# A change to a kernel

A Trainium2 kernel in raw Bass. Each change is traced through the code before it is run; then its result is given, and at the end why.

## The inputs

From the reference program:

~~~python
kernel_name = 'mk_dlrm_tower_d1_rec_r8_5d1e10'
~~~

The reference program's inputs, by name, type and shape:

~~~text
r_bottom_output: float32 [2048, 128]
ids: int32 [2048, 26]
tbl_0: float32 [12500, 128]
tbl_1: float32 [1250, 128]
tbl_2: float32 [12500, 128]
tbl_3: float32 [1250, 128]
tbl_4: float32 [125000, 128]
tbl_5: float32 [12500, 128]
tbl_6: float32 [1000, 128]
tbl_7: float32 [1000, 128]
tbl_8: float32 [1000, 128]
tbl_9: float32 [1000, 128]
tbl_10: float32 [1000, 128]
tbl_11: float32 [12500, 128]
tbl_12: float32 [1000, 128]
tbl_13: float32 [12500, 128]
tbl_14: float32 [12500, 128]
tbl_15: float32 [12500, 128]
tbl_16: float32 [1000, 128]
tbl_17: float32 [1250, 128]
tbl_18: float32 [1250, 128]
tbl_19: float32 [1250, 128]
tbl_20: float32 [12500, 128]
tbl_21: float32 [1000, 128]
tbl_22: float32 [1000, 128]
tbl_23: float32 [1250, 128]
tbl_24: float32 [1250, 128]
tbl_25: float32 [1000, 128]
W_top1: float32 [479, 512]
b_top1: float32 [512]
W_top2: float32 [512, 256]
b_top2: float32 [256]
W_top3: float32 [256, 1]
~~~

## The kernel

This version passes the check below.

~~~python
import concourse.bass as bass
from concourse import mybir
from contextlib import ExitStack
TABLES = 26
F = TABLES + 1
D = 128
BATCH = 2048
N1, N2 = 512, 256
S, J = 4, 64
BLOCK = S * J
BLOCKS = BATCH // BLOCK
HALVES = BLOCK // 128
FW = 32
GW = F - 1
ONEHOT = [(6, 7), (8, 9), (10, 12)]
VP, VK = 125, 8
ROWS = [(0, 1), (2, 3), (4, 5), (11, 13), (14, 15), (16, 17), (18, 19), (20, 21), (22, 23), (24, 25)]
NO, NR = len(ONEHOT), len(ROWS)
GROUPS = [(g, 3) for g in range(1, 25, 3)] + [(25, 2)]
def group_columns():
    at, out = 0, []
    for g, n in GROUPS:
        out.append(at)
        at += n * (g + n - 1)
    return out, at
GROUP_AT, ZUSED = group_columns()
ZC = 3
ZW = ZC * 128
A_UNITS = [("onehot", 0), ("rows", 0), ("rows", 1), ("onehot", 1), ("bottom", 0), ("rows", 2), ("rows", 3),
           ("onehot", 2), ("rows", 4), ("rows", 5), ("rows", 6), ("rows", 7), ("rows", 8), ("rows", 9)]
C_UNITS = [("columns", q) for q in range(9)] + [("chunk", c) for c in range(ZC)] + \
          [("layer1", 0), ("layer1", 1), ("layer2", 0), ("layer3", 0)]
NA, NC = len(A_UNITS) // 2, len(C_UNITS) // 2
GSETS = 8
NG = GSETS // 2
STEPS = [("A", 0)] + [("C", 0), ("C", 1), ("C", 2), ("A", 1), ("C", 3), ("C", 4), ("C", 5), ("A", 2),
         ("C", 6), ("C", 7), ("C", 8), ("C", 9), ("C", 10), ("C", 11), ("A", 3), ("C", 12), ("C", 13),
         ("A", 4), ("A", 5), ("A", 6), ("C", 14), ("A", 7), ("C", 15)] + [("A", u) for u in range(8, 14)] + \
        [("B", k) for k in range(GSETS)]
def dlrm_tower(nc, bottom, ids, ids_by_table, tables, w1, b1, w2, b2, w3, identity, vocab, out):
    fp32, bf16, i32 = mybir.dt.float32, mybir.dt.bfloat16, mybir.dt.int32
    ALU = mybir.AluOpType
    ACT = mybir.ActivationFunctionType
    ctx = ExitStack()
    with ctx:
        def sb(name, shape, dt=fp32):
            return ctx.enter_context(nc.sbuf_tensor(name, shape, dt))
        def pb(name, shape):
            return ctx.enter_context(nc.psum_tensor(name, shape, fp32))
        def sem(name):
            return ctx.enter_context(nc.semaphore(name))
        idx = [sb(f"idx{i}", [128, HALVES, TABLES], i32) for i in range(2)]
        rows = sb("rows", [128, NR, 2, HALVES, D])
        bottom_rows = sb("bottom_rows", [128, HALVES, D])
        ids_bc = sb("ids_bc", [128, NO, 2, BLOCK], i32)
        onehot = sb("onehot", [128, NO, 2, VK, BLOCK], bf16)
        table_raw = sb("table_raw", [128, 2 * NO, VK * D])
        table_hi = sb("table_hi", [128, 2 * NO, VK * D], bf16)
        table_mid = sb("table_mid", [128, 2 * NO, VK * D], bf16)
        table_lo = sb("table_lo", [128, 2 * NO, VK * D], bf16)
        vocab_sb = sb("vocab_sb", [128, VK])
        ident = sb("ident", [128, 128])
        XT = sb("XT", [128, J, S, FW])
        bottom_T = sb("bottom_T", [128, BLOCK])
        gram = sb("gram", [128, J, GW])
        pairs = sb("pairs", [J, S, ZW])
        pairs_T = sb("pairs_T", [128, ZC, BLOCK])
        h1 = sb("h1", [128, N1 // 128, BLOCK])
        h2 = sb("h2", [128, N2 // 128, BLOCK])
        y = sb("y", [1, BATCH])
        w1_sb = sb("w1_sb", [128, N1 // 128, N1])
        w2_sb = sb("w2_sb", [128, N1 // 128, N2])
        w3_sb = sb("w3_sb", [128, N2 // 128])
        b1_sb = sb("b1_sb", [128, N1 // 128])
        b2_sb = sb("b2_sb", [128, N2 // 128])
        psA = [pb(f"psA{i}", [128, 512]) for i in range(2)]
        psG = [pb(f"psG{i}", [128, 2, 512]) for i in range(2)]
        psC = [pb(f"psC{i}", [128, 512]) for i in range(2)]
        idx_ready = [sem(f"idx_ready{i}") for i in range(2)]
        rows_ready = [sem(f"rows_ready{p}") for p in range(NR)]
        bottom_ready = sem("bottom_ready")
        ids_ready = [sem(f"ids_ready{i}") for i in range(NO)]
        onehot_made = sem("onehot_made")
        table_ready = [sem(f"table_ready{i}") for i in range(2 * NO)]
        hi_made = sem("hi_made")
        rest_made = sem("rest_made")
        mid_made = sem("mid_made")
        table_split = sem("table_split")
        consts_ready = sem("consts_ready")
        vocab_ready = sem("vocab_ready")
        weights_ready = sem("weights_ready")
        pads_set = sem("pads_set")
        a_full = [sem(f"a_full{i}") for i in range(2)]
        a_done = [sem(f"a_done{i}") for i in range(2)]
        g_full = [sem(f"g_full{i}") for i in range(2)]
        g_done = [sem(f"g_done{i}") for i in range(2)]
        c_full = [sem(f"c_full{i}") for i in range(2)]
        c_done = [sem(f"c_done{i}") for i in range(2)]
        out_done = sem("out_done")
        XT_by_feature = XT[:, :, :, :].rearrange("p j s f -> p f s j")
        def features(kind, n):
            if kind == "bottom":
                return 0, 0, 1
            a, b = (ONEHOT if kind == "onehot" else ROWS)[n]
            return a + 1, b + 1, b - a
        def unit_count(kind, n, m):
            u = A_UNITS.index((kind, n))
            return u % 2, m * NA + (u // 2 + 1)
        def a_signal(kind, n, m):
            bank, count = unit_count(kind, n, m)
            return a_full[bank], count
        def as_register(engine, count):
            return count if isinstance(count, int) else engine.to_reg(count)
        block = ctx.enter_context(nc.Block())
        @block.sync
        def _(sp):
            def load_idx(m, at, parity):
                sp.dma_start(idx[parity][:, :, :], ids[bass.ds(at, BLOCK), :].rearrange(
                    "(h p) f -> p h f", p=128)).then_inc(idx_ready[parity], 16)
            def load_bottom(at):
                sp.dma_start(bottom_rows[:, :, :], bottom[bass.ds(at, BLOCK), :].rearrange(
                    "(h p) d -> p h d", p=128)).then_inc(bottom_ready, 16)
            def load_ids(i, at):
                a, b = ONEHOT[i]
                sp.dma_start(ids_bc[:, i, :, :], ids_by_table[a:b + 1:b - a, bass.ds(at, BLOCK)]
                             .partition_broadcast(128)).then_inc(ids_ready[i], 16)
            for m in range(2):
                load_idx(m, m * BLOCK, m)
            sp.dma_start(vocab_sb[0:VP, :], vocab).then_inc(vocab_ready, 16)
            for n, t in enumerate(t for pair in ONEHOT for t in pair):
                src = tables[t].rearrange("(p k) d -> p (k d)", k=VK)
                sp.dma_start(table_raw[0:112, n, :], src[0:112, :]).then_inc(table_ready[n], 16)
                sp.dma_start(table_raw[112:VP, n, :], src[112:VP, :]).then_inc(table_ready[n], 16)
                if n < NO:
                    load_ids(n, 0)
            sp.dma_start(ident[:, :], identity).then_inc(consts_ready, 16)
            load_bottom(0)
            sp.dma_start(w1_sb[:, :, :], w1.rearrange("(t p) n -> p t n", p=128)).then_inc(weights_ready, 16)
            sp.dma_start(w2_sb[:, :, :], w2.rearrange("(t p) n -> p t n", p=128)).then_inc(weights_ready, 16)
            sp.dma_start(w3_sb[:, :], w3).then_inc(weights_ready, 16)
            sp.dma_start(b1_sb[:, :], b1).then_inc(weights_ready, 16)
            sp.dma_start(b2_sb[:, :], b2).then_inc(weights_ready, 16)
            for i in range(2):
                sp.wait_ge(onehot_made, i + 1)
                load_ids(i, BLOCK)
            def refill(m, parity, more=2):
                if more >= 1:
                    sp.wait_ge(onehot_made, m * NO + 3)
                    load_ids(2, (m + 1) * BLOCK)
                    sp.wait_ge(*a_signal("bottom", 0, m))
                    load_bottom((m + 1) * BLOCK)
                if more >= 2:
                    for i in range(2):
                        sp.wait_ge(onehot_made, m * NO + 4 + i)
                        load_ids(i, (m + 2) * BLOCK)
                    sp.wait_ge(rows_ready[NR - 1], (m + 1) * 64)
                    load_idx(m + 2, (m + 2) * BLOCK, parity)
            with sp.Fori(0, BLOCKS // 2 - 1) as i:
                refill(i * 2, 0)
                refill(i * 2 + 1, 1)
            refill(BLOCKS - 2, 0, 1)
            sp.wait_ge(c_done[1], BLOCKS * NC)
            sp.dma_start(out.rearrange("b o -> o b"), y[0:1, :]).then_inc(out_done, 16)
            sp.wait_ge(out_done, 16)
        @block.gpsimd
        def _(pool):
            def gather_block(m, parity, visit, reuse=True):
                pool.wait_ge(idx_ready[parity], (visit + 1) * 16)
                for p, pair in enumerate(ROWS):
                    if reuse:
                        bank, count = unit_count("rows", p, m - 1)
                        count = as_register(pool, count)
                        pool.wait_ge(idx_ready[parity], 16)
                        pool.wait_ge(a_full[bank], count)
                    for n, t in enumerate(pair):
                        for h in range(HALVES):
                            nc.gpsimd.indirect_dma_start(
                                rows[:, p, n, h, :], None, tables[t],
                                bass.IndirectOffsetOnAxis(ap=idx[parity][:, h, t:t + 1], axis=0),
                            ).then_inc(rows_ready[p], 16)
            gather_block(0, 0, 0, reuse=False)
            gather_block(1, 1, 0)
            with pool.Fori(1, BLOCKS // 2) as i:
                gather_block(i * 2, 0, i)
                gather_block(i * 2 + 1, 1, i)
        @block.tensor
        def _(pe):
            def phase_a(u, m, first):
                kind, n = A_UNITS[u]
                bank = psA[u % 2]
                if not first or u >= 2:
                    pe.wait_ge(a_done[u % 2], m * NA + u // 2)
                if kind == "onehot":
                    if first:
                        pe.wait_ge(table_split, 2 * n + 2)
                    pe.wait_ge(onehot_made, m * NO + n + 1)
                    for i in range(2):
                        parts = [x for k in range(VK) for x in ((table_hi, k), (table_mid, k), (table_lo, k))]
                        for q, (part, k) in enumerate(parts):
                            last = nc.tensor.matmul(bank[:, i * BLOCK:(i + 1) * BLOCK],
                                                    part[0:VP, 2 * n + i, k * D:(k + 1) * D],
                                                    onehot[0:VP, n, i, k, :],
                                                    start=(q == 0), stop=(q == len(parts) - 1))
                    last.then_inc(a_full[u % 2], 1)
                elif kind == "bottom":
                    if first:
                        pe.wait_ge(consts_ready, 16)
                    pe.wait_ge(bottom_ready, (m + 1) * 16)
                    for h in range(HALVES):
                        last = nc.tensor.transpose(bank[:, h * 128:(h + 1) * 128], bottom_rows[:, h, :], ident[:, :])
                    last.then_inc(a_full[u % 2], 1)
                else:
                    if first:
                        pe.wait_ge(consts_ready, 16)
                    pe.wait_ge(rows_ready[n], (m + 1) * 64)
                    for i in range(2):
                        for h in range(HALVES):
                            last = nc.tensor.transpose(bank[:, (i * HALVES + h) * 128:(i * HALVES + h + 1) * 128],
                                                       rows[:, n, i, h, :], ident[:, :])
                    last.then_inc(a_full[u % 2], 1)
            def phase_b(k, m, first):
                if k == 0:
                    for i in range(2):
                        pe.wait_ge(a_done[i], (m + 1) * NA)
                    if first:
                        pe.wait_ge(pads_set, 1)
                if not first or k >= 2:
                    pe.wait_ge(g_done[k % 2], m * NG + k // 2)
                for i in range(8):
                    last = nc.tensor.matmul(psG[k % 2][:, i // 4, (i % 4) * S * GW:(i % 4 + 1) * S * GW],
                                            XT[:, 8 * k + i, :, :].rearrange("p s f -> p (s f)"), XT[:, 8 * k + i, :, 1:F],
                                            start=True, stop=True)
                last.then_inc(g_full[k % 2], 1)
            def phase_c(u, m, first):
                kind, n = C_UNITS[u]
                bank = psC[u % 2]
                bank_free = as_register(pe, m * NC + u // 2)
                if kind == "columns":
                    grams_there = as_register(pe, (m + 1) * NG)
                    pe.wait_ge(consts_ready, 16)
                    if n == 0:
                        for i in range(2):
                            pe.wait_ge(g_done[i], grams_there)
                elif kind == "chunk":
                    columns_there = [as_register(pe, m * NC + 5 - i) for i in range(2)]
                    pe.wait_ge(pads_set, 1)
                    if n == 0:
                        for i in range(2):
                            pe.wait_ge(c_done[i], columns_there[i])
                if not first or u >= 2:
                    pe.wait_ge(c_done[u % 2], bank_free)
                if kind == "columns":
                    g0, count = GROUPS[n]
                    for i in range(count):
                        last = nc.tensor.transpose(bank[0:J, i * 128:(i + 1) * 128], gram[:, :, g0 - 1 + i], ident[:, :])
                elif kind == "chunk":
                    for s in range(S):
                        last = nc.tensor.transpose(bank[:, s * J:(s + 1) * J], pairs[:, s, n * 128:(n + 1) * 128],
                                                   ident[0:J, 0:J])
                elif kind == "layer1":
                    if n == 0:
                        if first:
                            pe.wait_ge(weights_ready, 5 * 16)
                        pe.wait_ge(c_done[0], m * NC + 6)
                        pe.wait_ge(c_done[1], m * NC + 6)
                    for i in range(2):
                        for t in range(ZC + 1):
                            last = nc.tensor.matmul(bank[:, i * BLOCK:(i + 1) * BLOCK],
                                                    w1_sb[:, t, (2 * n + i) * 128:(2 * n + i + 1) * 128],
                                                    pairs_T[:, t, :] if t < ZC else bottom_T[:, :],
                                                    start=(t == 0), stop=(t == ZC))
                elif kind == "layer2":
                    pe.wait_ge(c_done[0], m * NC + 7)
                    pe.wait_ge(c_done[1], m * NC + 7)
                    for i in range(2):
                        for t in range(N1 // 128):
                            last = nc.tensor.matmul(bank[:, i * BLOCK:(i + 1) * BLOCK],
                                                    w2_sb[:, t, i * 128:(i + 1) * 128], h1[:, t, :],
                                                    start=(t == 0), stop=(t == N1 // 128 - 1))
                else:
                    pe.wait_ge(c_done[0], m * NC + 8)
                    for t in range(N2 // 128):
                        last = nc.tensor.matmul(bank[0:1, 0:BLOCK], w3_sb[:, t:t + 1], h2[:, t, :],
                                                start=(t == 0), stop=(t == N2 // 128 - 1))
                last.then_inc(c_full[u % 2], 1)
            def block_steps(m, first=False, second=False):
                for phase, u in STEPS:
                    if phase == "A":
                        phase_a(u, m, first)
                    elif phase == "B":
                        phase_b(u, m, first)
                    elif not first:
                        phase_c(u, m - 1, second)
            block_steps(0, first=True)
            block_steps(1, second=True)
            with pe.Fori(2, BLOCKS) as m:
                block_steps(m)
            for u in range(len(C_UNITS)):
                phase_c(u, BLOCKS - 1, False)
        def gram_views(k, s):
            lanes = slice(FW * s, FW * (s + 1))
            src = psG[k % 2][lanes, :, 0:4 * S * GW].rearrange("p b (j s g) -> p b j s g", s=S, g=GW)[:, :, :, s, :]
            dst = gram[lanes, 8 * k:8 * k + 8, :].rearrange("p (b j) g -> p b j g", b=2)
            return dst, src
        def pair_views(n):
            g0, count = GROUPS[n]
            width = g0 + count - 1
            src = psC[n % 2][0:J, 0:count * 128].rearrange("p (g s f) -> p g s f", s=S, f=FW)[:, :, :, 0:width]
            dst = pairs[:, :, GROUP_AT[n]:GROUP_AT[n] + count * width].rearrange("p s (g f) -> p g s f", g=count)
            return dst, src
        def xt_views(u):
            a, b, step = features(*A_UNITS[u])
            count = 1 if a == b else 2
            src = psA[u % 2][:, 0:count * BLOCK].rearrange("p (f s j) -> p f s j", s=S, j=J)
            return XT_by_feature[:, a:b + 1:step, :, :], src
        @block.vector
        def _(dve):
            nc.vector.memset(XT[:, :, :, F:], 0.0)
            nc.vector.memset(pairs[:, :, ZUSED:], 0.0).then_inc(pads_set, 1)
            def make_onehot(i, m, first=False):
                dve.wait_ge(ids_ready[i], (m + 1) * 16)
                if not first:
                    dve.wait_ge(*a_signal("onehot", i, m - 1))
                for n in range(2):
                    for k in range(VK):
                        last = nc.vector.tensor_scalar(onehot[0:VP, i, n, k, :], ids_bc[0:VP, i, n, :],
                                                       vocab_sb[0:VP, k:k + 1], None, ALU.is_equal)
                last.then_inc(onehot_made, 1)
            def split_table(n):
                dve.wait_ge(hi_made, n + 1)
                nc.vector.tensor_tensor(table_raw[0:VP, n, :], table_raw[0:VP, n, :], table_hi[0:VP, n, :],
                                        ALU.subtract).then_inc(rest_made, 1)
                dve.wait_ge(mid_made, n + 1)
                nc.vector.tensor_tensor(table_lo[0:VP, n, :], table_raw[0:VP, n, :], table_mid[0:VP, n, :],
                                        ALU.subtract).then_inc(table_split, 1)
            for n in range(2):
                split_table(n)
            dve.wait_ge(vocab_ready, 16)
            make_onehot(0, 0, first=True)
            for n in range(2, 2 * NO):
                split_table(n)
            make_onehot(1, 0, first=True)
            def phase_a(u, m):
                dve.wait_ge(a_full[0], m * NA + u // 2 + 1)
                dst, src = xt_views(u)
                if A_UNITS[u][0] == "bottom":
                    nc.vector.tensor_copy(bottom_T[:, :], psA[0][:, 0:BLOCK])
                nc.vector.tensor_copy(dst, src).then_inc(a_done[0], 1)
            def phase_b(k, m):
                dve.wait_ge(g_full[0], m * NG + k // 2 + 1)
                for s in range(S):
                    dst, src = gram_views(k, s)
                    last = nc.vector.tensor_copy(dst, src)
                last.then_inc(g_done[0], 1)
            def phase_c(u, m):
                kind, n = C_UNITS[u]
                dve.wait_ge(c_full[0], m * NC + u // 2 + 1)
                if kind == "columns":
                    dst, src = pair_views(n)
                    last = nc.vector.tensor_copy(dst, src)
                elif kind == "chunk":
                    last = nc.vector.tensor_copy(pairs_T[:, n, :], psC[0][:, 0:BLOCK])
                else:
                    h, bias = (h1, b1_sb) if kind == "layer1" else (h2, b2_sb)
                    for i in range(2):
                        last = nc.vector.tensor_scalar(h[:, 2 * n + i, :], psC[0][:, i * BLOCK:(i + 1) * BLOCK],
                                                       bias[:, 2 * n + i:2 * n + i + 1], 0.0, ALU.add, ALU.max)
                last.then_inc(c_done[0], 1)
            def block_steps(m, first=False, second=False, final=False):
                if second:
                    dve.wait_ge(weights_ready, 5 * 16)
                for phase, u in STEPS:
                    if phase == "A":
                        kind, n = A_UNITS[u]
                        if kind == "onehot":
                            if n == 0:
                                make_onehot(2, m, first)
                            elif not final:
                                make_onehot(n - 1, m + 1)
                        if u % 2 == 0:
                            phase_a(u, m)
                    elif phase == "B":
                        if u % 2 == 0:
                            phase_b(u, m)
                    elif not first and u % 2 == 0:
                        phase_c(u, m - 1)
            block_steps(0, first=True)
            block_steps(1, second=True)
            with dve.Fori(2, BLOCKS - 1) as m:
                block_steps(m)
            block_steps(BLOCKS - 1, final=True)
            for u in range(0, len(C_UNITS), 2):
                phase_c(u, BLOCKS - 1)
        @block.scalar
        def _(act):
            for n in range(2 * NO):
                act.wait_ge(table_ready[n], 32)
                nc.scalar.copy(table_hi[0:VP, n, :], table_raw[0:VP, n, :]).then_inc(hi_made, 1)
                act.wait_ge(rest_made, n + 1)
                nc.scalar.copy(table_mid[0:VP, n, :], table_raw[0:VP, n, :]).then_inc(mid_made, 1)
            def phase_a(u, m):
                act.wait_ge(a_full[1], m * NA + u // 2 + 1)
                dst, src = xt_views(u)
                nc.scalar.copy(dst, src).then_inc(a_done[1], 1)
            def phase_b(k, m):
                act.wait_ge(g_full[1], m * NG + k // 2 + 1)
                for s in range(S):
                    dst, src = gram_views(k, s)
                    last = nc.scalar.copy(dst, src)
                last.then_inc(g_done[1], 1)
            def phase_c(u, m):
                kind, n = C_UNITS[u]
                act.wait_ge(c_full[1], m * NC + u // 2 + 1)
                if kind == "columns":
                    dst, src = pair_views(n)
                    last = nc.scalar.copy(dst, src)
                elif kind == "chunk":
                    last = nc.scalar.copy(pairs_T[:, n, :], psC[1][:, 0:BLOCK])
                elif kind == "layer1":
                    for i in range(2):
                        last = nc.scalar.activation(h1[:, 2 * n + i, :], psC[1][:, i * BLOCK:(i + 1) * BLOCK],
                                                    ACT.Relu, bias=b1_sb[:, 2 * n + i:2 * n + i + 1])
                else:
                    last = nc.scalar.copy(y[0:1, bass.ds(m * BLOCK, BLOCK)], psC[1][0:1, 0:BLOCK])
                last.then_inc(c_done[1], 1)
            def block_steps(m, first=False, second=False):
                if second:
                    act.wait_ge(weights_ready, 5 * 16)
                for phase, u in STEPS:
                    if u % 2 == 1:
                        if phase == "A":
                            phase_a(u, m)
                        elif phase == "B":
                            phase_b(u, m)
                        elif not first:
                            phase_c(u, m - 1)
            block_steps(0, first=True)
            block_steps(1, second=True)
            with act.Fori(2, BLOCKS) as m:
                block_steps(m)
            for u in range(1, len(C_UNITS), 2):
                phase_c(u, BLOCKS - 1)
def w1_rows():
    rows = [-1] * ZW
    for (g0, count), at in zip(GROUPS, GROUP_AT):
        width = g0 + count - 1
        for i in range(count):
            for f in range(g0 + i):
                rows[at + i * width + f] = f * F - f * (f + 1) // 2 + (g0 + i - f - 1)
    pairs = F * (F - 1) // 2
    return rows + list(range(pairs, pairs + D))
def kernel(**inputs):
    import numpy as np
    import concourse.bacc as bacc
    from concourse.bass_utils import run_bass_kernel_spmd as run
    nc = bacc.Bacc("TRN2", target_bir_lowering=False, num_devices=1)
    src = np.array(w1_rows())
    w1 = np.zeros((ZW + D, N1), inputs["W_top1"].dtype)
    w1[src >= 0] = np.asarray(inputs["W_top1"])[src[src >= 0]]
    arrays = {
        "bottom": inputs["r_bottom_output"],
        "ids": inputs["ids"],
        "ids_by_table": np.asarray(inputs["ids"]).T,
        **{f"tbl_{t}": inputs[f"tbl_{t}"] for t in range(TABLES)},
        "w1": w1,
        "b1": np.asarray(inputs["b_top1"]).reshape(N1 // 128, 128).T,
        "w2": inputs["W_top2"],
        "b2": np.asarray(inputs["b_top2"]).reshape(N2 // 128, 128).T,
        "w3": np.asarray(inputs["W_top3"]).reshape(N2 // 128, 128).T,
        "identity": np.eye(128, dtype=np.float32),
        "vocab": np.arange(VP * VK, dtype=np.float32).reshape(VP, VK),
    }
    arrays = {f"in_{k}": np.ascontiguousarray(a) for k, a in arrays.items()}
    aps = {k[3:]: nc.dram_tensor(k, a.shape, mybir.dt.from_np(a.dtype), kind="ExternalInput").ap()
           for k, a in arrays.items()}
    out = nc.dram_tensor("out_y", (BATCH, 1), mybir.dt.float32, kind="ExternalOutput").ap()
    dlrm_tower(nc, aps["bottom"], aps["ids"], aps["ids_by_table"], [aps[f"tbl_{t}"] for t in range(TABLES)],
               aps["w1"], aps["b1"], aps["w2"], aps["b2"], aps["w3"], aps["identity"], aps["vocab"], out)
    return run(nc, [arrays], core_ids=[0]).results[0]["out_y"]
~~~

## The check

Each version is built for the chip and then run in the instruction-level simulator with its race detector on. The run must end, and the outputs must be finite and agree with the reference within bounds. A version can fail by a data race, a semaphore race, a deadlock, NaN or inf, wrong values, a read of memory that it has not written, or a refusal by the build. The simulator fills memory that was never written with NaN and refuses most reads of bytes that still belong to an earlier tile.

## Change 1, to the kernel above

~~~diff
--- before.py
+++ after.py
@@ -12,8 +12,9 @@
 HALVES = BLOCK // 128
 FW = 32
 GW = F - 1
-ONEHOT = [(6, 7), (8, 9), (10, 12)]
+ONEHOT = [6, 7, 8, 9, 10, 12]
 VP, VK = 125, 8
+RING = 3
 ROWS = [(0, 1), (2, 3), (4, 5), (11, 13), (14, 15), (16, 17), (18, 19), (20, 21), (22, 23), (24, 25)]
 NO, NR = len(ONEHOT), len(ROWS)
 GROUPS = [(g, 3) for g in range(1, 25, 3)] + [(25, 2)]
@@ -26,19 +27,21 @@
 GROUP_AT, ZUSED = group_columns()
 ZC = 3
 ZW = ZC * 128
-A_UNITS = [("onehot", 0), ("rows", 0), ("rows", 1), ("onehot", 1), ("bottom", 0), ("rows", 2), ("rows", 3),
-           ("onehot", 2), ("rows", 4), ("rows", 5), ("rows", 6), ("rows", 7), ("rows", 8), ("rows", 9)]
+A_UNITS = [[("onehot", 0), ("onehot", 1), ("bottom", 0), ("onehot", 2)], [("rows", p) for p in range(NR)]]
+NA = [len(units) for units in A_UNITS]
 C_UNITS = [("columns", q) for q in range(9)] + [("chunk", c) for c in range(ZC)] + \
           [("layer1", 0), ("layer1", 1), ("layer2", 0), ("layer3", 0)]
-NA, NC = len(A_UNITS) // 2, len(C_UNITS) // 2
+NC = len(C_UNITS) // 2
 GSETS = 8
-NG = GSETS // 2
-STEPS = [("A", 0)] + [("C", 0), ("C", 1), ("C", 2), ("A", 1), ("C", 3), ("C", 4), ("C", 5), ("A", 2),
-         ("C", 6), ("C", 7), ("C", 8), ("C", 9), ("C", 10), ("C", 11), ("A", 3), ("C", 12), ("C", 13),
-         ("A", 4), ("A", 5), ("A", 6), ("C", 14), ("A", 7), ("C", 15)] + [("A", u) for u in range(8, 14)] + \
-        [("B", k) for k in range(GSETS)]
+STEPS = [("onehot", 0), ("C", 0), ("C", 1), ("rows", 0), ("C", 2), ("C", 3), ("onehot", 1), ("C", 4), ("C", 5),
+         ("rows", 1), ("C", 6), ("C", 7), ("onehot", 2), ("C", 8), ("rows", 2), ("C", 9),
+         ("C", 10), ("C", 11), ("rows", 3), ("C", 12), ("rows", 4), ("C", 13), ("onehot", 3), ("rows", 5),
+         ("bottom", 0), ("C", 14), ("rows", 6), ("rows", 7), ("onehot", 4), ("rows", 8), ("onehot", 5), ("rows", 9),
+         ("C", 15)] + [("B", k) for k in range(GSETS)]
+MAKE = {("C", 12): [(3, 0), (4, 0)], ("C", 14): [(5, 0), (0, 1)], ("B", 0): [(1, 1)], ("B", 4): [(2, 1)]}
+NOT_MADE_AHEAD = 3
 def dlrm_tower(nc, bottom, ids, ids_by_table, tables, w1, b1, w2, b2, w3, identity, vocab, out):
-    fp32, bf16, i32 = mybir.dt.float32, mybir.dt.bfloat16, mybir.dt.int32
+    fp32, fp32r, i32 = mybir.dt.float32, mybir.dt.float32r, mybir.dt.int32
     ALU = mybir.AluOpType
     ACT = mybir.ActivationFunctionType
     ctx = ExitStack()
@@ -52,12 +55,11 @@
         idx = [sb(f"idx{i}", [128, HALVES, TABLES], i32) for i in range(2)]
         rows = sb("rows", [128, NR, 2, HALVES, D])
         bottom_rows = sb("bottom_rows", [128, HALVES, D])
-        ids_bc = sb("ids_bc", [128, NO, 2, BLOCK], i32)
-        onehot = sb("onehot", [128, NO, 2, VK, BLOCK], bf16)
-        table_raw = sb("table_raw", [128, 2 * NO, VK * D])
-        table_hi = sb("table_hi", [128, 2 * NO, VK * D], bf16)
-        table_mid = sb("table_mid", [128, 2 * NO, VK * D], bf16)
-        table_lo = sb("table_lo", [128, 2 * NO, VK * D], bf16)
+        ids_bc = sb("ids_bc", [128, NO, BLOCK], i32)
+        onehot = sb("onehot", [128, RING, VK, BLOCK], fp32r)
+        table_raw = sb("table_raw", [128, 2, VK * D])
+        table_hi = sb("table_hi", [128, NO, VK * D], fp32r)
+        table_lo = sb("table_lo", [128, NO, VK * D], fp32r)
         vocab_sb = sb("vocab_sb", [128, VK])
         ident = sb("ident", [128, 128])
         XT = sb("XT", [128, J, S, FW])
@@ -79,12 +81,11 @@
         idx_ready = [sem(f"idx_ready{i}") for i in range(2)]
         rows_ready = [sem(f"rows_ready{p}") for p in range(NR)]
         bottom_ready = sem("bottom_ready")
+        onehot_used = sem("onehot_used")
         ids_ready = [sem(f"ids_ready{i}") for i in range(NO)]
         onehot_made = sem("onehot_made")
-        table_ready = [sem(f"table_ready{i}") for i in range(2 * NO)]
+        table_ready = [sem(f"table_ready{i}") for i in range(2)]
         hi_made = sem("hi_made")
-        rest_made = sem("rest_made")
-        mid_made = sem("mid_made")
         table_split = sem("table_split")
         consts_ready = sem("consts_ready")
         vocab_ready = sem("vocab_ready")
@@ -92,23 +93,20 @@
         pads_set = sem("pads_set")
         a_full = [sem(f"a_full{i}") for i in range(2)]
         a_done = [sem(f"a_done{i}") for i in range(2)]
-        g_full = [sem(f"g_full{i}") for i in range(2)]
-        g_done = [sem(f"g_done{i}") for i in range(2)]
+        g_full = sem("g_full")
+        g_done = [sem(f"g_done{e}") for e in ("vector", "scalar")]
         c_full = [sem(f"c_full{i}") for i in range(2)]
         c_done = [sem(f"c_done{i}") for i in range(2)]
         out_done = sem("out_done")
         XT_by_feature = XT[:, :, :, :].rearrange("p j s f -> p f s j")
-        def features(kind, n):
+        def xt_views(kind, n):
             if kind == "bottom":
-                return 0, 0, 1
-            a, b = (ONEHOT if kind == "onehot" else ROWS)[n]
-            return a + 1, b + 1, b - a
-        def unit_count(kind, n, m):
-            u = A_UNITS.index((kind, n))
-            return u % 2, m * NA + (u // 2 + 1)
-        def a_signal(kind, n, m):
-            bank, count = unit_count(kind, n, m)
-            return a_full[bank], count
+                return XT_by_feature[:, 0:1, :, :], psA[0][:, 0:BLOCK].rearrange("p (f s j) -> p f s j", s=S, j=J)
+            a, b = ROWS[n] if kind == "rows" else ONEHOT[2 * n:2 * n + 2]
+            src = psA[kind == "rows"][:, 0:2 * BLOCK].rearrange("p (f s j) -> p f s j", s=S, j=J)
+            return XT_by_feature[:, a + 1:b + 2:b - a, :, :], src
+        def a_count(bank, unit, m):
+            return m * NA[bank] + (A_UNITS[bank].index(unit) + 1)
         def as_register(engine, count):
             return count if isinstance(count, int) else engine.to_reg(count)
         block = ctx.enter_context(nc.Block())
@@ -121,37 +119,38 @@
                 sp.dma_start(bottom_rows[:, :, :], bottom[bass.ds(at, BLOCK), :].rearrange(
                     "(h p) d -> p h d", p=128)).then_inc(bottom_ready, 16)
             def load_ids(i, at):
-                a, b = ONEHOT[i]
-                sp.dma_start(ids_bc[:, i, :, :], ids_by_table[a:b + 1:b - a, bass.ds(at, BLOCK)]
+                sp.dma_start(ids_bc[:, i, :], ids_by_table[ONEHOT[i]:ONEHOT[i] + 1, bass.ds(at, BLOCK)]
                              .partition_broadcast(128)).then_inc(ids_ready[i], 16)
             for m in range(2):
                 load_idx(m, m * BLOCK, m)
             sp.dma_start(vocab_sb[0:VP, :], vocab).then_inc(vocab_ready, 16)
-            for n, t in enumerate(t for pair in ONEHOT for t in pair):
-                src = tables[t].rearrange("(p k) d -> p (k d)", k=VK)
-                sp.dma_start(table_raw[0:112, n, :], src[0:112, :]).then_inc(table_ready[n], 16)
-                sp.dma_start(table_raw[112:VP, n, :], src[112:VP, :]).then_inc(table_ready[n], 16)
-                if n < NO:
-                    load_ids(n, 0)
+            for i in range(NO):
+                load_ids(i, 0)
             sp.dma_start(ident[:, :], identity).then_inc(consts_ready, 16)
             load_bottom(0)
+            for n, t in enumerate(ONEHOT):
+                src = tables[t].rearrange("(p k) d -> p (k d)", k=VK)
+                if n >= 2:
+                    sp.wait_ge(table_split, n - 1)
+                sp.dma_start(table_raw[0:112, n % 2, :], src[0:112, :]).then_inc(table_ready[n % 2], 16)
+                sp.dma_start(table_raw[112:VP, n % 2, :], src[112:VP, :]).then_inc(table_ready[n % 2], 16)
             sp.dma_start(w1_sb[:, :, :], w1.rearrange("(t p) n -> p t n", p=128)).then_inc(weights_ready, 16)
             sp.dma_start(w2_sb[:, :, :], w2.rearrange("(t p) n -> p t n", p=128)).then_inc(weights_ready, 16)
             sp.dma_start(w3_sb[:, :], w3).then_inc(weights_ready, 16)
             sp.dma_start(b1_sb[:, :], b1).then_inc(weights_ready, 16)
             sp.dma_start(b2_sb[:, :], b2).then_inc(weights_ready, 16)
-            for i in range(2):
+            for i in range(NOT_MADE_AHEAD):
                 sp.wait_ge(onehot_made, i + 1)
                 load_ids(i, BLOCK)
             def refill(m, parity, more=2):
-                if more >= 1:
-                    sp.wait_ge(onehot_made, m * NO + 3)
-                    load_ids(2, (m + 1) * BLOCK)
-                    sp.wait_ge(*a_signal("bottom", 0, m))
-                    load_bottom((m + 1) * BLOCK)
+                sp.wait_ge(a_full[0], a_count(0, ("bottom", 0), m))
+                load_bottom((m + 1) * BLOCK)
+                for i in range(NOT_MADE_AHEAD, NO):
+                    sp.wait_ge(onehot_made, m * NO + i + 1)
+                    load_ids(i, (m + 1) * BLOCK)
                 if more >= 2:
-                    for i in range(2):
-                        sp.wait_ge(onehot_made, m * NO + 4 + i)
+                    for i in range(NOT_MADE_AHEAD):
+                        sp.wait_ge(onehot_made, (m + 1) * NO + i + 1)
                         load_ids(i, (m + 2) * BLOCK)
                     sp.wait_ge(rows_ready[NR - 1], (m + 1) * 64)
                     load_idx(m + 2, (m + 2) * BLOCK, parity)
@@ -168,10 +167,9 @@
                 pool.wait_ge(idx_ready[parity], (visit + 1) * 16)
                 for p, pair in enumerate(ROWS):
                     if reuse:
-                        bank, count = unit_count("rows", p, m - 1)
-                        count = as_register(pool, count)
+                        count = as_register(pool, a_count(1, ("rows", p), m - 1))
                         pool.wait_ge(idx_ready[parity], 16)
-                        pool.wait_ge(a_full[bank], count)
+                        pool.wait_ge(a_full[1], count)
                     for n, t in enumerate(pair):
                         for h in range(HALVES):
                             nc.gpsimd.indirect_dma_start(
@@ -185,58 +183,60 @@
                 gather_block(i * 2 + 1, 1, i)
         @block.tensor
         def _(pe):
-            def phase_a(u, m, first):
-                kind, n = A_UNITS[u]
-                bank = psA[u % 2]
-                if not first or u >= 2:
-                    pe.wait_ge(a_done[u % 2], m * NA + u // 2)
-                if kind == "onehot":
-                    if first:
-                        pe.wait_ge(table_split, 2 * n + 2)
-                    pe.wait_ge(onehot_made, m * NO + n + 1)
-                    for i in range(2):
-                        parts = [x for k in range(VK) for x in ((table_hi, k), (table_mid, k), (table_lo, k))]
-                        for q, (part, k) in enumerate(parts):
-                            last = nc.tensor.matmul(bank[:, i * BLOCK:(i + 1) * BLOCK],
-                                                    part[0:VP, 2 * n + i, k * D:(k + 1) * D],
-                                                    onehot[0:VP, n, i, k, :],
-                                                    start=(q == 0), stop=(q == len(parts) - 1))
-                    last.then_inc(a_full[u % 2], 1)
-                elif kind == "bottom":
-                    if first:
-                        pe.wait_ge(consts_ready, 16)
-                    pe.wait_ge(bottom_ready, (m + 1) * 16)
+            def onehot_table(t, m, first):
+                if t % 2 == 0 and not (first and t == 0):
+                    pe.wait_ge(a_done[0], a_count(0, ("onehot", t // 2), m) - 1)
+                if first:
+                    pe.wait_ge(table_split, t + 1)
+                pe.wait_ge(onehot_made, m * NO + t + 1)
+                parts = [(part, k) for k in range(VK) for part in (table_hi, table_lo)]
+                for q, (part, k) in enumerate(parts):
+                    last = nc.tensor.matmul(psA[0][:, t % 2 * BLOCK:(t % 2 + 1) * BLOCK],
+                                            part[0:VP, t, k * D:(k + 1) * D], onehot[0:VP, t % RING, k, :],
+                                            start=(q == 0), stop=(q == len(parts) - 1))
+                if t % 2 == 1:
+                    last.then_inc(a_full[0], 1)
+                else:
+                    last.then_inc(onehot_used, 1)
+            def bottom_output(m, first):
+                pe.wait_ge(a_done[0], a_count(0, ("bottom", 0), m) - 1)
+                if first:
+                    pe.wait_ge(consts_ready, 16)
+                pe.wait_ge(bottom_ready, (m + 1) * 16)
+                for h in range(HALVES):
+                    last = nc.tensor.transpose(psA[0][:, h * 128:(h + 1) * 128], bottom_rows[:, h, :], ident[:, :])
+                last.then_inc(a_full[0], 1)
+            def gathered_rows(p, m, first):
+                if not (first and p == 0):
+                    pe.wait_ge(a_done[1], a_count(1, ("rows", p), m) - 1)
+                if first:
+                    pe.wait_ge(consts_ready, 16)
+                pe.wait_ge(rows_ready[p], (m + 1) * 64)
+                for i in range(2):
                     for h in range(HALVES):
-                        last = nc.tensor.transpose(bank[:, h * 128:(h + 1) * 128], bottom_rows[:, h, :], ident[:, :])
-                    last.then_inc(a_full[u % 2], 1)
-                else:
-                    if first:
-                        pe.wait_ge(consts_ready, 16)
-                    pe.wait_ge(rows_ready[n], (m + 1) * 64)
-                    for i in range(2):
-                        for h in range(HALVES):
-                            last = nc.tensor.transpose(bank[:, (i * HALVES + h) * 128:(i * HALVES + h + 1) * 128],
-                                                       rows[:, n, i, h, :], ident[:, :])
-                    last.then_inc(a_full[u % 2], 1)
+                        last = nc.tensor.transpose(psA[1][:, (i * HALVES + h) * 128:(i * HALVES + h + 1) * 128],
+                                                   rows[:, p, i, h, :], ident[:, :])
+                last.then_inc(a_full[1], 1)
             def phase_b(k, m, first):
                 if k == 0:
                     for i in range(2):
-                        pe.wait_ge(a_done[i], (m + 1) * NA)
+                        pe.wait_ge(a_done[i], (m + 1) * NA[i])
                     if first:
                         pe.wait_ge(pads_set, 1)
                 if not first or k >= 2:
-                    pe.wait_ge(g_done[k % 2], m * NG + k // 2)
+                    for e in range(2):
+                        pe.wait_ge(g_done[e], m * GSETS + k - 1)
                 for i in range(8):
                     last = nc.tensor.matmul(psG[k % 2][:, i // 4, (i % 4) * S * GW:(i % 4 + 1) * S * GW],
                                             XT[:, 8 * k + i, :, :].rearrange("p s f -> p (s f)"), XT[:, 8 * k + i, :, 1:F],
                                             start=True, stop=True)
-                last.then_inc(g_full[k % 2], 1)
+                last.then_inc(g_full, 1)
             def phase_c(u, m, first):
                 kind, n = C_UNITS[u]
                 bank = psC[u % 2]
                 bank_free = as_register(pe, m * NC + u // 2)
                 if kind == "columns":
-                    grams_there = as_register(pe, (m + 1) * NG)
+                    grams_there = as_register(pe, (m + 1) * GSETS)
                     pe.wait_ge(consts_ready, 16)
                     if n == 0:
                         for i in range(2):
@@ -284,13 +284,17 @@
                                                 start=(t == 0), stop=(t == N2 // 128 - 1))
                 last.then_inc(c_full[u % 2], 1)
             def block_steps(m, first=False, second=False):
-                for phase, u in STEPS:
-                    if phase == "A":
-                        phase_a(u, m, first)
-                    elif phase == "B":
-                        phase_b(u, m, first)
+                for step, n in STEPS:
+                    if step == "onehot":
+                        onehot_table(n, m, first)
+                    elif step == "rows":
+                        gathered_rows(n, m, first)
+                    elif step == "bottom":
+                        bottom_output(m, first)
+                    elif step == "B":
+                        phase_b(n, m, first)
                     elif not first:
-                        phase_c(u, m - 1, second)
+                        phase_c(n, m - 1, second)
             block_steps(0, first=True)
             block_steps(1, second=True)
             with pe.Fori(2, BLOCKS) as m:
@@ -308,47 +312,41 @@
             src = psC[n % 2][0:J, 0:count * 128].rearrange("p (g s f) -> p g s f", s=S, f=FW)[:, :, :, 0:width]
             dst = pairs[:, :, GROUP_AT[n]:GROUP_AT[n] + count * width].rearrange("p s (g f) -> p g s f", g=count)
             return dst, src
-        def xt_views(u):
-            a, b, step = features(*A_UNITS[u])
-            count = 1 if a == b else 2
-            src = psA[u % 2][:, 0:count * BLOCK].rearrange("p (f s j) -> p f s j", s=S, j=J)
-            return XT_by_feature[:, a:b + 1:step, :, :], src
         @block.vector
         def _(dve):
             nc.vector.memset(XT[:, :, :, F:], 0.0)
             nc.vector.memset(pairs[:, :, ZUSED:], 0.0).then_inc(pads_set, 1)
-            def make_onehot(i, m, first=False):
-                dve.wait_ge(ids_ready[i], (m + 1) * 16)
-                if not first:
-                    dve.wait_ge(*a_signal("onehot", i, m - 1))
-                for n in range(2):
-                    for k in range(VK):
-                        last = nc.vector.tensor_scalar(onehot[0:VP, i, n, k, :], ids_bc[0:VP, i, n, :],
-                                                       vocab_sb[0:VP, k:k + 1], None, ALU.is_equal)
+            def make_onehot(t, m, first=False):
+                dve.wait_ge(ids_ready[t], (m + 1) * 16)
+                if not (first and t < RING):
+                    before, block_of = (t - RING, m) if t >= RING else (t - RING + NO, m - 1)
+                    if before % 2 == 1:
+                        dve.wait_ge(a_full[0], a_count(0, ("onehot", before // 2), block_of))
+                    else:
+                        dve.wait_ge(onehot_used, block_of * (NO // 2) + before // 2 + 1)
+                for k in range(VK):
+                    last = nc.vector.tensor_scalar(onehot[0:VP, t % RING, k, :], ids_bc[0:VP, t, :],
+                                                   vocab_sb[0:VP, k:k + 1], None, ALU.is_equal)
                 last.then_inc(onehot_made, 1)
             def split_table(n):
                 dve.wait_ge(hi_made, n + 1)
-                nc.vector.tensor_tensor(table_raw[0:VP, n, :], table_raw[0:VP, n, :], table_hi[0:VP, n, :],
-                                        ALU.subtract).then_inc(rest_made, 1)
-                dve.wait_ge(mid_made, n + 1)
-                nc.vector.tensor_tensor(table_lo[0:VP, n, :], table_raw[0:VP, n, :], table_mid[0:VP, n, :],
-                                        ALU.subtract).then_inc(table_split, 1)
-            for n in range(2):
+                nc.vector.tensor_tensor(table_lo[0:VP, n, :], table_raw[0:VP, n % 2, :],
+                                        table_hi[0:VP, n, :].bitcast(fp32), ALU.subtract).then_inc(table_split, 1)
+            dve.wait_ge(vocab_ready, 16)
+            for n in range(NOT_MADE_AHEAD):
+                make_onehot(n, 0, first=True)
                 split_table(n)
-            dve.wait_ge(vocab_ready, 16)
-            make_onehot(0, 0, first=True)
-            for n in range(2, 2 * NO):
+            for n in range(NOT_MADE_AHEAD, NO):
                 split_table(n)
-            make_onehot(1, 0, first=True)
-            def phase_a(u, m):
-                dve.wait_ge(a_full[0], m * NA + u // 2 + 1)
-                dst, src = xt_views(u)
-                if A_UNITS[u][0] == "bottom":
+            def phase_a(kind, n, m):
+                dve.wait_ge(a_full[0], a_count(0, (kind, n), m))
+                if kind == "bottom":
                     nc.vector.tensor_copy(bottom_T[:, :], psA[0][:, 0:BLOCK])
+                dst, src = xt_views(kind, n)
                 nc.vector.tensor_copy(dst, src).then_inc(a_done[0], 1)
             def phase_b(k, m):
-                dve.wait_ge(g_full[0], m * NG + k // 2 + 1)
-                for s in range(S):
+                dve.wait_ge(g_full, m * GSETS + k + 1)
+                for s in (0, 1):
                     dst, src = gram_views(k, s)
                     last = nc.vector.tensor_copy(dst, src)
                 last.then_inc(g_done[0], 1)
@@ -369,21 +367,18 @@
             def block_steps(m, first=False, second=False, final=False):
                 if second:
                     dve.wait_ge(weights_ready, 5 * 16)
-                for phase, u in STEPS:
-                    if phase == "A":
-                        kind, n = A_UNITS[u]
-                        if kind == "onehot":
-                            if n == 0:
-                                make_onehot(2, m, first)
-                            elif not final:
-                                make_onehot(n - 1, m + 1)
-                        if u % 2 == 0:
-                            phase_a(u, m)
-                    elif phase == "B":
-                        if u % 2 == 0:
-                            phase_b(u, m)
-                    elif not first and u % 2 == 0:
-                        phase_c(u, m - 1)
+                for step, n in STEPS:
+                    for t, ahead in MAKE.get((step, n), []):
+                        if not (final and ahead):
+                            make_onehot(t, m + ahead, first)
+                    if step == "onehot" and n % 2 == 1:
+                        phase_a("onehot", n // 2, m)
+                    elif step == "bottom":
+                        phase_a("bottom", 0, m)
+                    elif step == "B":
+                        phase_b(n, m)
+                    elif step == "C" and not first and n % 2 == 0:
+                        phase_c(n, m - 1)
             block_steps(0, first=True)
             block_steps(1, second=True)
             with dve.Fori(2, BLOCKS - 1) as m:
@@ -393,18 +388,16 @@
                 phase_c(u, BLOCKS - 1)
         @block.scalar
         def _(act):
-            for n in range(2 * NO):
-                act.wait_ge(table_ready[n], 32)
-                nc.scalar.copy(table_hi[0:VP, n, :], table_raw[0:VP, n, :]).then_inc(hi_made, 1)
-                act.wait_ge(rest_made, n + 1)
-                nc.scalar.copy(table_mid[0:VP, n, :], table_raw[0:VP, n, :]).then_inc(mid_made, 1)
-            def phase_a(u, m):
-                act.wait_ge(a_full[1], m * NA + u // 2 + 1)
-                dst, src = xt_views(u)
+            for n in range(NO):
+                act.wait_ge(table_ready[n % 2], (n // 2 + 1) * 32)
+                nc.scalar.copy(table_hi[0:VP, n, :], table_raw[0:VP, n % 2, :]).then_inc(hi_made, 1)
+            def phase_a(p, m):
+                act.wait_ge(a_full[1], a_count(1, ("rows", p), m))
+                dst, src = xt_views("rows", p)
                 nc.scalar.copy(dst, src).then_inc(a_done[1], 1)
             def phase_b(k, m):
-                act.wait_ge(g_full[1], m * NG + k // 2 + 1)
-                for s in range(S):
+                act.wait_ge(g_full, m * GSETS + k + 1)
+                for s in (2, 3):
                     dst, src = gram_views(k, s)
                     last = nc.scalar.copy(dst, src)
                 last.then_inc(g_done[1], 1)
@@ -426,14 +419,13 @@
             def block_steps(m, first=False, second=False):
                 if second:
                     act.wait_ge(weights_ready, 5 * 16)
-                for phase, u in STEPS:
-                    if u % 2 == 1:
-                        if phase == "A":
-                            phase_a(u, m)
-                        elif phase == "B":
-                            phase_b(u, m)
-                        elif not first:
-                            phase_c(u, m - 1)
+                for step, n in STEPS:
+                    if step == "rows":
+                        phase_a(n, m)
+                    elif step == "B":
+                        phase_b(n, m)
+                    elif step == "C" and not first and n % 2 == 1:
+                        phase_c(n, m - 1)
             block_steps(0, first=True)
             block_steps(1, second=True)
             with act.Fori(2, BLOCKS) as m:
~~~

### Trace

1. The diff in order.
 - Constants: `ONEHOT` becomes six tables. `RING = 3` is new, and `NO` becomes 6.
 - `A_UNITS` is split per bank: `psA[0]` has 4 units and `psA[1]` has 10. `STEPS` is rewritten and `MAKE` is new.
 - Buffers: `ids_bc`, `onehot` (3 slots), `table_raw` (2 slots), and `table_hi`/`table_lo` in fp32r. `table_mid` goes.
 - Semaphores: `onehot_used` is new and `g_full` is single. `g_done` is per engine, `table_ready` has two entries, and `rest_made`/`mid_made` go.
 - SP: per-table ids loads, table loads through two slots, and a reordered `refill`.
 - Pool: waits on `a_full[1]` only.
 - PE: `onehot_table`, `bottom_output`, `gathered_rows`, and `phase_b` waits.
 - DVE and ACT: `make_onehot`, `split_table`, and `phase_b` by lanes.

2. Space. `onehot` was 3*2*8*256*2 = 24576 bytes and is now 3*8*256*4 = 24576. `table_raw` goes from 24576 to 8192. The split tables go from 3*12288 = 36864 to 2*24576 = 49152. `ids_bc` stays at 6144. The net is 4096 bytes less, so space closes.

3. Table staging. SP for n=2 does `sp.wait_ge(table_split, n - 1)`, that is 1, before refilling slot 0. `table_split` 1 follows the DVE subtract of table 0, which waited `hi_made` 1, which follows ACT's copy. Both readers of slot 0 are therefore finished.
 ACT's wait is `(n // 2 + 1) * 32`: 32 at n=0, 64 at n=2, 96 at n=4. The two loads of one visit add 32. The next visit's loads are issued only after ACT has passed the earlier wait, so no foreign increment meets a wait. For n=5 SP needs `table_split` 4, and DVE's opening runs the first four splits with no wait on later SP work. This closes.

4. The split itself. `table_hi` is written as fp32r by ACT. DVE reads it as `.bitcast(fp32)`, so the remainder is taken against the stored bytes. `table_lo` is written as fp32r, and the one-hot holds 0 and 1. Both matmul operands are fp32r, N is 256, and the output is fp32 PSUM within one bank. Two terms leave only a second-order remainder. The Trainium skill does not give the width of fp32r, so the exact residue stays open, but it is small.

5. Order of `onehot_made`. The opening makes 0,1,2 of block 0. Each block then makes 3,4 (C 12), 5 and next-0 (C 14), next-1 (B 0), next-2 (B 4). The count for (t, m) is m*6+t+1, which is exactly PE's wait `m * NO + t + 1`. The final block skips the ahead entries. The order and count agree.

6. Does `first` drop a needed ring wait? In block 0, `make_onehot(t, m + ahead, first)` is called for (0,1), (1,1), (2,1) with `first=True` and t < 3, so the wait is skipped. Yet these slots hold tables 3, 4, 5 of block 0.
 - (0,1) at C 14 overwrites slot 0. DVE earlier ran step ("onehot", 3), where `phase_a` waited `a_full[0]` >= 2. PE raises that on the last matmul of table 3.
 - (1,1) at B 0 overwrites slot 1. DVE earlier ran ("onehot", 5), waiting `a_full[0]` >= 4, raised by table 5's last matmul. Table 4's matmuls precede it, and per the Trainium skill's PSUM page, matmuls complete in program order.
 - (2,1) at B 4: slot 2 held table 5, which the same wait covers.
 The skipped waits are therefore redundant, and the suspicion closes on DVE's `a_full` waits.

7. Ring waits elsewhere. (3,0): before=0, `onehot_used` >= 1, raised by table 0. (4,0): before=1, `a_full[0]` >= 1. (5,0): before=2, `onehot_used` >= 2. In block 1, (3,1) needs 1*3+1 = 4, table 0 of block 1. In a middle block (1, m+1) needs m*3+3, table 4 of block m. All of these are PE steps earlier than the DVE step in `STEPS`, so no cycle arises here.

8. Bank 0 of `psA`. Units run onehot0, onehot1, bottom, onehot2. `STEPS` runs tables 0–3, bottom, tables 4–5, in agreement. Even t waits `a_done[0]` >= count-1: table 2 needs 1, table 4 needs 3, and table 0 of block m needs 4m. Odd t writes columns 256..511, and its `start` clears bank bits of a completed group, keeping the data. DVE reads only after the odd table. This closes.
 Bank 1: `gathered_rows` p needs 10m+p from ACT, and rows 0–9 appear once in order. Pool's reuse wait is 10(m-1)+p+1 on `a_full[1]`, the transpose of that pair.

9. Gram. PE writes set k into `psG[k % 2]` after both `g_done` reach 8m+k-1, the count for set k-2. At m=1, k=0 this is 7, which is set 6. DVE takes `s in (0, 1)`, lanes 0–63, and ACT takes `(2, 3)`, lanes 64–127, possibly at once in one bank. Is that a bank conflict? The Trainium skill's PSUM page says accesses in different quadrants of one bank ran clean, and these never share a quadrant. The `gram` destinations are disjoint partitions. `columns` waits both `g_done` at 8(m+1). This closes.

10. SP supply. The opening loads ids 0–5 for block 0 and 0–2 for block 1. `refill(m)` loads bottom m+1 after `a_full[0]` 4m+3, ids 3–5 for m+1 after 6m+4..6, and ids 0–2 for m+2 after 6(m+1)+1..3. (0, m+1) is made in block m and needs `refill(m-1)`, whose waits were met by B 4 of block m-1. The last call is `refill(6, 0, 1)`, which loads bottom and ids 3–5 of block 7; `refill(5)` loaded ids 0–2 of 7. No missing load and no cycle.

11. `bottom_T` and `XT`. Bottom in block m comes after C 13 in PE order, so layer1 of m-1 has read `bottom_T` before DVE passes `a_full[0]`. `XT` writes of the next block wait on PE steps after phase B. Feature slices: 6,7 gives 7,8; 10,12 gives 11,13; pair 11,13 gives 12,14. They are disjoint, and `phase_b` waits 4(m+1) and 10(m+1). This closes.

12. Operand shapes. `ids_by_table[ONEHOT[i]:ONEHOT[i] + 1, ...].partition_broadcast(128)` formerly gave two rows matching [128, 2, 256]. With one row the form may be [128, 1, 256] against `ids_bc[:, i, :]`, [128, 256]. The element counts agree and addresses correspond one for one. Whether the builder objects to the unit dimension is not shown, so this is a residual build risk and not a finding.

13. Weighing. No race, cycle or unwritten read was found. The riskiest new access is DVE's write of ring slots 0–2 for block 1 without a ring wait; `dve.wait_ge(a_full[0], a_count(0, (kind, n), m))` in `phase_a` closes it. What remains is the unit dimension of the ids load and the fp32r acceptance. The forecast is that the version passes.

Verdict before the run: it passes the check (chance of passing: 74 in 100).

### Result

The version passed the check.

## Why change 1 passed

A near version deadlocked:

~~~text
DeadlockException: Deadlock detected!
simulate(): machine quiescent with 50 timeline(s) still parked — deadlock:
  core 0 I-2076: parked on SemWait { wait: SyncWait { sync_type: semaphore, id: 129, ant_name: Some("a_full0"), wait_mode: sem_ge_imm, wait_value: Some(2), wait_reg: None }, receive_overhead_ns: 7 }
  core 0 I-2577: parked on SemWait { wait: SyncWait { sync_type: semaphore, id: 130, ant_name: Some("a_full1"), wait_mode: sem_ge_imm, wait_value: Some(4), wait_reg: None }, receive_overhead_ns: 8 }
[cut]
~~~

From that version to this one:

~~~diff
--- before.py
+++ after.py
@@ -35,9 +35,9 @@
 GSETS = 8
 STEPS = [("onehot", 0), ("C", 0), ("C", 1), ("rows", 0), ("C", 2), ("C", 3), ("onehot", 1), ("C", 4), ("C", 5),
-         ("rows", 1), ("C", 6), ("C", 7), ("onehot", 2), ("C", 8), ("rows", 2), ("C", 9), ("onehot", 3),
-         ("C", 10), ("C", 11), ("rows", 3), ("C", 12), ("rows", 4), ("C", 13), ("bottom", 0), ("rows", 5),
-         ("C", 14), ("rows", 6), ("rows", 7), ("onehot", 4), ("rows", 8), ("onehot", 5), ("rows", 9), ("C", 15)] + \
-        [("B", k) for k in range(GSETS)]
-MAKE = {("C", 12): [(3, 0), (4, 0)], ("C", 13): [(5, 0), (0, 1)], ("C", 14): [(1, 1), (2, 1)]}
+         ("rows", 1), ("C", 6), ("C", 7), ("onehot", 2), ("C", 8), ("rows", 2), ("C", 9),
+         ("C", 10), ("C", 11), ("rows", 3), ("C", 12), ("rows", 4), ("C", 13), ("onehot", 3), ("rows", 5),
+         ("bottom", 0), ("C", 14), ("rows", 6), ("rows", 7), ("onehot", 4), ("rows", 8), ("onehot", 5), ("rows", 9),
+         ("C", 15)] + [("B", k) for k in range(GSETS)]
+MAKE = {("C", 12): [(3, 0), (4, 0)], ("C", 14): [(5, 0), (0, 1)], ("B", 0): [(1, 1)], ("B", 4): [(2, 1)]}
 NOT_MADE_AHEAD = 3
 def dlrm_tower(nc, bottom, ids, ids_by_table, tables, w1, b1, w2, b2, w3, identity, vocab, out):
~~~

The easiest place to break is a two-way dependency between two in-order streams. PE's `onehot_table` 3 waits `pe.wait_ge(onehot_made, m * NO + t + 1)`, and DVE's step ("onehot", 3) waits `a_full[0]` for that table's matmuls. DVE must therefore make table 3 before that step. `MAKE = {("C", 12): [(3, 0), (4, 0)], ...` makes it at ("C", 12), and this version's `STEPS` puts ("onehot", 3) after ("C", 13).

The near version put ("onehot", 3) after ("C", 9), with the make still at ("C", 12). In block 0 DVE parks on `a_full0` >= 2, which only table 3 raises, while PE needs `onehot_made` 4, which DVE would raise later. The message shows the wait of 2 on `a_full0`. The message does not name the engines, but in the code only DVE's step ("onehot", 3) of block 0 waits for 2 there. The wait of 4 on `a_full1` fits ACT at rows 3, and equally Pool's reuse wait for the same unit; rows 3 follows ("onehot", 3) on PE, so either one only waits behind the deadlock.

The near version also made (1, 1) and (2, 1) at ("C", 14). With `first=True` skipping the ring wait, block 0 would overwrite slots 1 and 2 before tables 4 and 5 are used; not run. The move to ("B", 0) and ("B", 4) closes that.

The trace in hindsight. The forecast was right. Steps 5 and 6 carry most of it: the `onehot_made` count equals `m * NO + t + 1`, and the ring waits skipped in block 0 are covered by `a_full[0]` 2 and 4. The gap is the direction that deadlocked nearby. Step 7 tests DVE waiting for PE, but no step sets DVE's make of table 3 before DVE's own wait on that table. With table 3 made at ("C", 12) and waited at ("onehot", 3), later, it holds.

Step 12 left the unit dimension of the ids load as a guess about the builder, and step 4 left the fp32r residue open. The pass settles both for this check; it says nothing about the chip.

To carry over. When producer work on an in-order engine is moved in a shared step list, check that each item is made before that same engine's first wait for a result computed from it, as well as checking the ring-reuse waits and counts.
